# A change to a kernel

A Trainium2 kernel in raw Bass. Each change is traced through the code before it is run; then its result is given, and at the end why.

## The inputs

From the reference program:

~~~python
kernel_name = 'mk_cond_resid_d2_seqx_r2_319e91'
~~~

The reference program's inputs, by name, type and shape:

~~~text
x: float32 [8, 512, 2048]
itok_B_6_15: int32 [8]
itok_B_0_23: int32 [8]
L0_cond_base_weight: float32 [2048, 2048]
L0_cond_base_bias: float32 [2048]
L0_cond_lora_A_w: float32 [32, 16, 2048]
L0_cond_lora_B_w: float32 [32, 2048, 16]
L1_cond_W: float32 [2048, 2048]
L1_cond_b: float32 [2048]
L1_cond_lora_As: float32 [32, 2048, 16]
L1_cond_lora_Bs: float32 [32, 16, 2048]
~~~

## The kernel

This version passes the check below. Parts that the changes do not touch are left out, as marked.

~~~python
import concourse.bass as bass
from concourse import mybir
from contextlib import ExitStack
P = 128
PRODUCTS = (
    ("M5", ((0, 0), (0, 1)), +1, ((1, 1),), 0, (((0, 0), -1), ((0, 1), +1))),
    ("M3", ((0, 0),), 0, ((0, 1), (1, 1)), -1, (((0, 1), +1), ((1, 1), +1))),
    ("M2", ((1, 0), (1, 1)), +1, ((0, 0),), 0, (((1, 0), +1), ((1, 1), -1))),
    ("M4", ((1, 1),), 0, ((1, 0), (0, 0)), -1, (((0, 0), +1), ((1, 0), +1))),
    ("M1", ((0, 0), (1, 1)), +1, ((0, 0), (1, 1)), +1, (((0, 0), +1), ((1, 1), +1))),
    ("M7", ((0, 1), (1, 1)), -1, ((1, 0), (1, 1)), +1, (((0, 0), +1),)),
    ("M6", ((1, 0), (0, 0)), -1, ((0, 0), (0, 1)), +1, (((1, 1), +1),)),
)
NPROD = len(PRODUCTS)
M5, M3, M2, M4, M1, M7, M6 = range(NPROD)
UP = {M3: (1, 0, +1), M4: (0, 1, +1), M7: (0, 2, -1), M6: (1, 2, +1)}
# ... lines 17 to 19 left out
for late, early in ((M4, M3), (M6, M7)):
    for table in (UP_AFTER, B_SPLIT_AT, B_LOAD_AT):
        table[late] = table[early]
# ... lines 23 to 27 left out
def two_layer_lora_kernel(nc, x_t, ids0, ids1, w0_t, w1_t, bias0, bias1,
                          lora_a0, lora_a1, lora_b0, lora_b1, out_t):
    fp32, f32r, i32 = mybir.dt.float32, mybir.dt.float32r, mybir.dt.int32
# ... lines 31 to 33 left out
    BATCH, KT, _, T = x_t.shape
    MT = w0_t.shape[0]
    DIM = KT * P
    SLOTS, RANK, _ = lora_b0.shape
    MH = MT // 2
    KH = KT // 2
    KS = KH // 2
    SW = KS * P
    R2 = 2 * RANK
    QUADS = P // R2
    TT = T // P
    STEPS = MH * 2
    RAW = 4
    RAW2 = 3
    RING = 3
    XRING = 10
    XS = 3
    BANKS = 4
    B_PLACES = 4
    assert KT == MT and MH == 8 and KH == 8 and BATCH * RANK == P and R2 == 32 and TT == 4
    PRE = MT * P // (2 * T)
    NPL = PRE + BATCH // 2
# ... lines 56 to 58 left out
    PAIRS = [(2 * mp + mm, h) for mp in range(MH // 2) for h in range(2) for mm in range(2)]
    FOURS = [(4 * mq + mm, h) for mq in range(MH // 4) for h in range(2) for mm in range(4)]
    def order(q):
        return PAIRS if q == 0 else FOURS
    def freed(q, h):
        return max(j for j, (_, hh) in enumerate(order(q)) if hh == h)
# ... lines 65 to 70 left out
        pl, i = divmod(q, NPROD)
# ... lines 72 to 75 left out
    for i, pr in enumerate(PRODUCTS):
        for u, (blk, sign) in enumerate(pr[5]):
# ... lines 78 to 92 left out
        pl, i = divmod(q, NPROD)
        return ((pl - PRE) * len(UPS) + UPS.index(i)) * MH + m
    def b_units_at(g, table):
        out = []
        for q in (g // STEPS, g // STEPS + 1):
            if PRE * NPROD <= q < NQ and q % NPROD in UP:
                out += [(q, m) for m in range(MH) if q * STEPS + table[q % NPROD][m] == g]
# ... lines 100 to 113 left out
        pl, i = divmod(q, NPROD)
# ... lines 115 to 130 left out
    PARTS = [(pair, mg, at) for pair, ats in TURN_AT for mg, at in zip((0, 2, 1, 3), ats)]
    NPART = len(PARTS)
    PART_OF = {p[:2]: n for n, p in enumerate(PARTS)}
    PARTS_AT = {g: [n for n, p in enumerate(PARTS) if p[2] == g] for g in range(-1, STEPS)}
    PIN, PRAW = 4, 4
    PART_G_AT = [max(at + 2, 1) if n < NPART - 2 else at + 3 for n, (_, _, at) in enumerate(PARTS)]
    PART_ENDS = {max(n for n, p in enumerate(PARTS) if p[0] == pair): pair for pair, _, _ in PARTS}
# ... lines 138 to 149 left out
    with ctx:
# ... lines 151 to 156 left out
        def sem(name):
            return ctx.enter_context(nc.semaphore(name))
# ... lines 159 to 161 left out
        ag_t = nc.dram_tensor("ag_t", (BATCH, P, KT * RANK), fp32).ap()
        pb_t = nc.dram_tensor("pb_t", (3, BATCH, R2, DIM // 2), fp32).ap()
# ... lines 164 to 171 left out
        w_raw = sb("w_raw", [P, RAW, SW])
        w_second = sb("w_second", [P, RAW2, SW])
        w_hi = sb("w_hi", [P, RING, KS, P], f32r)
        w_lo = sb("w_lo", [P, RING, KS, P], f32r)
        a_split = sb("a_split", [P, KH, QUADS, R2], f32r)
        a_raw = sb("a_raw", [P, 2, KT, RANK])
        b_raw = sb("b_raw", [P, 2, P])
        b_split = sb("b_split", [P, 2, P], f32r)
        h_split = sb("h_split", [P, 2, T], f32r)
        q_half = sb("q_half", [P, T // 2])
# ... lines 182 to 184 left out
        h_bias = sb("h_bias", [P, BATCH])
        ids = sb("ids", [1, 2, BATCH], i32)
        def over(name, shape, dt, first, byte=0):
            return nc.alloc_sbuf_tensor_at(name, shape, dt, offset=home[first] + byte)
        K1 = 1024
        a_lo = over("a_lo", [P, KH, P], f32r, "a_raw")
        c_acc = over("c_acc", [P, 2, T], fp32, "h_split")
        b_half0 = over("b_half0", [P, KH * P], fp32, "a_raw")
        b_half1 = over("b_half1", [P, KH * P], fp32, "a_split")
        a1_raw = over("a1_raw", [P, BATCH, KT, RANK], fp32, "x_in", 16 * K1)
        b0_rows = over("b0_rows", [P, DIM], fp32, "c_out", 24 * K1)
        b0t_raw = over("b0t_raw", [P, KT, P], fp32, "c_out", 4 * K1)
        b0t_pair = over("b0t_pair", [P, 2, KT * (P + 2) + 32], f32r, "c_out", 12 * K1)
        b0t_lo, b0t_hi = (b0t_pair[:, i, 0:KT * (P + 2)].rearrange("p (k n) -> p k n", n=P + 2) for i in range(2))
        mask = over("mask", [P, P], fp32, "xop_hi", 18 * K1)
        e_bd = over("e_bd", [P, P], fp32, "xop_hi", 18 * K1 + 512)
        e_hi = over("e_hi", [P, P], f32r, "xop_hi", 19 * K1)
        e_lo = over("e_lo", [P, P], f32r, "xop_hi", 19 * K1 + 512)
        e_col = over("e_col", [P, 1], fp32, "q_half")
        b1_rows = over("b1_rows", [P, DIM], fp32, "x_in", 24 * K1)
        b1_hi = over("b1_hi", [P, DIM], f32r, "c_out", 4 * K1)
        b1_lo = over("b1_lo", [P, DIM], f32r, "x_in", 16 * K1)
        q_rows = over("q_rows", [P, DIM], fp32, "c_out", 24 * K1)
        qd_rows = over("qd_rows", [P, DIM // 2], fp32, "c_out", 12 * K1)
        b1d_rows = over("b1d_rows", [P, DIM // 2], fp32, "xop_lo", 16 * K1)
        a1_hi = over("a1_hi", [P, KT, BATCH, RANK], f32r, "x_in", 32 * K1)
        a1_lo = over("a1_lo", [P, KT, BATCH, RANK], f32r, "x_in", 40 * K1)
        w0_part = over("w0_part", [P, PIN, 4, 2 * P], fp32, "x_in")
        v_part = over("v_part", [P, PRAW, 2, SW], fp32, "c_out", 32 * K1)
        vp_hi = over("vp_hi", [P, 2, 2, SW], f32r, "c_out", 48 * K1)
        vp_lo = over("vp_lo", [P, 2, 2, SW], f32r, "c_out", 56 * K1)
        g_row = [over("g_row0", [P, T], fp32, "h_split"), over("g_row1", [P, T], fp32, "w_second", 4 * K1),
                 over("g_row2", [P, T], fp32, "w_second"), over("g_row3", [P, T], fp32, "w_second", 2 * K1)]
        ag = over("ag", [P, BATCH, KT, RANK], fp32, "c_out", 32 * K1)
        x_pre = over("x_pre", [P, 4, TT, KH, P], fp32, "x_in")
        c_pre = over("c_pre", [P, 4, TT, KH, P], fp32, "c_out")
# ... lines 221 to 226 stand in the diff
        t_bank = x_sum[0:2]
        part_bank = [acc[2], x_sum[2]]
        part_g = acc[3]
        ident_made = sem("ident_made")
        mask_made = sem("mask_made")
        h_bias_zero = sem("h_bias_zero")
        b0_loaded = sem("b0_loaded")
        b1_loaded = sem("b1_loaded")
        a1_loaded = sem("a1_loaded")
        t_filled = sem("t_filled")
        t_copied = sem("t_copied")
# ... lines 238 to 260 left out
        part_stored = [sem(f"part_stored{i}") for i in range(PRAW)]
        vp_hi_ready = sem("vp_hi_ready")
        vp_lo_ready = sem("vp_lo_ready")
        gp_done = sem("gp_done")
        gp_copied = sem("gp_copied")
# ... lines 266 to 271 stand in the diff
        w_summed = sem("w_summed")
        w_hi_ready = sem("w_hi_ready")
        w_lo_ready = sem("w_lo_ready")
        x_loaded = [sem(f"x_loaded{b}") for b in range(4)]
        u_diag_added = sem("u_diag_added")
# ... lines 277 to 284 left out
        a_pre_summed = sem("a_pre_summed")
# ... lines 286 to 305 left out
        def block_no(half, th):
            return half * 2 + th
        def as_tiles(ap):
            return ap.rearrange("p (o n) -> p o n", o=TT)
# ... lines 310 to 317 left out
        def x_tile(q, which, k):
            dh, th = PRODUCTS[q % NPROD][3][which]
            return x_of(q // NPROD, block_no(dh, th), k)
        def b_home(bu):
            n = bu % B_PLACES
# ... lines 323 to 332 stand in the diff
            return (pl * 2 + (1 - th) + 1) * TT
        def c_diag_count(blk, m):
            return ((0, 1), (0, 0), (1, 0), (1, 1)).index(blk) * TT + m % TT + 1
        U_DIAG_AT = {(0, M5, 10): (0, 1), (0, M3, 1): (0, 0), (0, M6, 3): (1, 1), (1, M2, 2): (1, 0)}
# ... lines 337 to 344 left out
        def slot_free_step(n):
            q, k = divmod(n, KH)
            return q * STEPS + freed(q, k // KS) + 1
# ... lines 348 to 353 left out
        def a_copies(v, which):
            half = a_half(v) if v % 2 else 1 - a_half(v)
            return (a_raw[:, which, half * KH:(half + 1) * KH, :].rearrange("p k (o r) -> p k o r", o=1)
                    .broadcast_to([P, KH, QUADS, RANK]))
# ... lines 358 to 373 left out
        def quarters_at(g, table):
            out = []
            for q in (g // STEPS - 1, g // STEPS):
                pl, i = divmod(q, NPROD)
                if 0 <= pl < PRE and i in table:
                    out += [(pl * 2 + 1 - DOWN[i][0], e) for e, at in enumerate(table[i]) if q * STEPS + at == g]
# ... lines 380 to 384 left out
        def q_home(u, e):
            at = q_place(u, e)
            return q_acc[:, at - 1, :] if at else q_half[:, :]
        def wait_all_stored(eng, units):
            for place in range(3):
                eng.wait_ge(p_stored[place], q_uses(place, units, 0) * 16)
# ... lines 391 to 395 left out
        def scale_at(g):
            q, j = divmod(g, STEPS)
            pl, i = divmod(q, NPROD)
            for n, (_, at, slots) in enumerate(C_ADD[pl] if pl < PRE else ()):
# ... lines 400 to 407 left out
        def _(sp):
            def load_part(n):
# ... lines 410 to 412 left out
                sp.dma_start(w0_part[:, n % PIN, :, :],
                             w0_t[mg * KS:(mg + 1) * KS, :, 2 * pair * P:(2 * pair + 2) * P].rearrange("m p n -> p m n")
                             ).then_inc(part_loaded[n % PIN], 16)
            def store_part(n):
                pair, mg, _ = PARTS[n]
                sp.wait_ge(part_copied, 2 * n + 2)
                sp.dma_start(v_t[2 * pair:2 * pair + 2, :, mg * SW:(mg + 1) * SW].rearrange("d p n -> p d n"),
                             v_part[:, n % PRAW, :, :]).then_inc(part_stored[n % PRAW], 16)
            def adapter_of(layer, b):
                return sp.value_load(ids[0:1, layer, b:b + 1], min_val=0, max_val=SLOTS - 1)
            def load_w(s):
# ... lines 424 to 438 left out
                oh, dh = PRODUCTS[i][1][0]
                col = (dh * KH + h * KS) * P
                sp.dma_start(w_raw[:, r, :], w_t[oh * MH + m, :, col:col + SW]).then_inc(wa_loaded[r], 16)
            def load_x(pl, half, th, k):
                b = block_no(half, th)
# ... lines 444 to 451 stand in the diff
            def load_a_pre(v):
                sp.wait_ge(down_done, v)
                if v == 1:
                    sp.wait_ge(b0t_stored, 16)
                half = a_half(v) if v % 2 else 0
                n = KH * P
                sp.dma_start(b_half0[:, :], b0t_t[:, half * n:(half + 1) * n]).then_inc(a_pre_loaded, 16)
                if v % 2 == 0:
                    sp.dma_start(b_half1[:, :], b0t_t[:, n:]).then_inc(a_pre_loaded, 16)
            def load_a(u):
# ... lines 462 to 468 left out
                sp.dma_start(a_raw[:, 0, :, :], lora_a0[bass.ds(adapter_of(0, b), 1), :, :]
                             .rearrange("o p (k r) -> (o p) k r", r=RANK)).then_inc(a_loaded, 16)
                sp.dma_start(a_raw[:, 1, :, :], ag_t[b, :, :].rearrange("p (k r) -> p k r", r=RANK)
                             ).then_inc(a_loaded, 16)
            def load_b(q, m):
                pl, i = divmod(q, NPROD)
                bu = b_unit(q, m)
                th, rows, _ = UP[i]
                if bu == 0:
# ... lines 478 to 480 left out
                    sp.wait_ge(b1_stored, BATCH * 16)
                if bu >= B_PLACES:
                    sp.wait_ge(b_lo_ready, bu - B_PLACES + 1)
                sp.dma_start(b_home(bu),
                             pb_t[rows, 2 * (pl - PRE) + th:2 * (pl - PRE) + th + 1, :, m * P:(m + 1) * P]
                             .broadcast_to([QUADS, R2, P])).then_inc(b_loaded[bu % B_PLACES], 16)
# ... lines 487 to 508 left out
            def store_p(u, e):
# ... lines 510 to 515 left out
                else:
                    dst = pb_t[2 if diff else pl, :, 0:RANK, col:col + T // 2]
                sp.dma_start(dst, q_home(u, e)).then_inc(p_stored[q_place(u, e)], 16)
            def store(q, m):
                pl, i = divmod(q, NPROD)
                for u, (blk, _) in enumerate(PRODUCTS[i][5]):
                    if FINAL[blk] == (i, u):
                        oh, th = blk
                        b = block_no(oh, th)
                        sp.wait_ge(c_updated, upd_count(q, m, u))
                        if pl < PRE:
                            if by_columns(pl, b) and m % 2 == 0:
                                continue
                            if oh == pl and m // TT == th:
                                sp.wait_ge(c_diag_done, c_diag_count(blk, m))
                            o, row = (2 * pl + th) * TT, (oh * MH + m) * P
                            if by_columns(pl, b):
                                src = c_pre[:, b, :, m - 1:m + 1, :].rearrange("p o m n -> p o (m n)")
                                row -= P
                            else:
                                src = as_tiles(c_out[:, b, m, :])
                            sp.dma_start(wc_t[o:o + TT, :, row:(oh * MH + m + 1) * P].rearrange("o p n -> p o n"), src
                                         ).then_inc(out_stored[b], 16)
# ... lines 539 to 557 stand in the diff
                sp.dma_start(bias[:, l, :], bias_d).then_inc(bias_loaded, 16)
            for n in PARTS_AT[-1]:
                store_part(n)
            for g in range(NG):
                q, j = divmod(g, STEPS)
                pl, i = divmod(q, NPROD)
                s = g + 6
                for n in PARTS_AT.get(g - 1, []) if g > 0 else []:
                    if n + PIN < NPART:
                        load_part(n + PIN)
# ... lines 568 to 578 stand in the diff
                if g == 5:
                    sp.wait_ge(t_copied, E_USE + 1)
                    sp.dma_start(hb_t.rearrange("(p o) -> p o", o=1), e_col[:, :]).then_inc(h_bias_stored, 16)
                if g == 7:
                    sp.wait_ge(t_filled, T_USES)
                    sp.wait_ge(b1d_ready, 1)
                if g in (7, 8):
                    for k in range(4 * (g - 7), 4 * (g - 7) + 4):
                        load_x(0, 0, 1, k)
                if g == 9:
# ... lines 589 to 591 left out
                    sp.dma_start(pb_t[2, :, RANK:R2, :], b1d_rows[:, :]).then_inc(small_stored, 16)
                if q == M1 and j < BATCH:
                    sp.dma_start(pb_t[0:2, j, RANK:R2, :].rearrange("h r n -> r h n"),
                                 lora_b1[bass.ds(adapter_of(1, j), 1), :, :].rearrange("o r (h n) -> (o r) h n", h=2)
                                 ).then_inc(b1_stored, 16)
                if g == 10:
                    sp.wait_ge(h_bias_stored, 16)
                    sp.wait_ge(h_bias_zero, 1)
                    for quad in (0, 2, 3):
                        sp.dma_start(h_bias[quad * R2 + RANK:(quad + 1) * R2, :],
                                     hb_t.rearrange("(b r) -> r b", r=RANK),
                                     allow_slow_non_contiguous=True).then_inc(h_bias_loaded, 16)
                if q == M3 and j < 2:
                    sp.wait_ge(part_filled, 2 * NPART)
                    for k in range(4 * j, 4 * j + 4):
                        load_x(0, 0, 0, k)
# ... lines 608 to 611 left out
                if q == M3 and j in X_BY_A1_LO + X_BY_A1_TWICE:
# ... lines 613 to 615 left out
                    load_x(0, 1, 0, k)
# ... lines 617 to 620 left out
                if pl + 1 < NPL and i == M7 and j >= 2 and (j % 2 == 0 or j == 15):
                    load_x(pl + 1, 1, 1, (j - 1) // 2)
                if pl + 1 < NPL and i == M6:
                    for n in range(2 * KH):
                        if j == 2 + n * 14 // 16:
                            load_x(pl + 1, 0, 1 - n // KH, n % KH)
                if pl > 0 and i == M3 and j == 0:
                    sp.wait_ge(c_scaled, min(pl, PRE) * 2 * KT)
                if pl > 0 and i == M3 and j % 2 == 0:
                    load_x(pl, 1, 0, j // 2)
# ... lines 631 to 651 left out
            for b in range(4):
                sp.wait_ge(out_stored[b], stores(b, NPL) * 16)
        @block.gpsimd
        def _(pool):
            nc.gpsimd.memset(ident[:, :], 1.0).then_inc(ident_made, 1)
# ... lines 657 to 662 stand in the diff
                                    base=0, channel_multiplier=1).then_inc(mask_made, 1)
# ... lines 664 to 669 stand in the diff
                if s >= RAW:
# ... lines 671 to 676 stand in the diff
                    part = slice(4 * n, 4 * n + 4)
                    nc.gpsimd.tensor_tensor(a1_twice[:, part, :, :], f(a1_hi[:, part, :, :]), f(a1_lo[:, part, :, :]),
                                            ALU.add).then_inc(a1_summed, 1)
                    pool.wait_ge(a1_summed, 2 * n + 1)
                    nc.gpsimd.tensor_tensor(a1_twice[:, part, :, :], a1_twice[:, part, :, :], a1_twice[:, part, :, :],
                                            ALU.add).then_inc(a1_summed, 1)
                for m in range(KH):
                    pool.wait_ge(c_updated, upd_count(M5, m, th))
                    pool.wait_ge(x_loaded[th], KH * 16)
                    pool.wait_ge(u_diag_added, u_diag_count(0, th))
                    nc.gpsimd.tensor_tensor(c_of(0, th, m), c_of(0, th, m), x_of(0, th, m),
                                            ALU.add).then_inc(resid_added, 1)
            for s in range(STEPS, NG):
                sign = PRODUCTS[s // STEPS % NPROD][2]
                if is_sum_w(s):
# ... lines 692 to 694 left out
                    nc.gpsimd.tensor_tensor(w_raw[:, r, :], w_raw[:, r, :], w_second[:, n % RAW2, :],
                                            ALU.add if sign > 0 else ALU.subtract).then_inc(w_summed, 1)
        @block.scalar
        def _(act_e):
            def copy_part(n, mm):
                act_e.wait_ge(part_filled, 2 * n + mm + 1)
                if n >= PRAW and mm == 0:
# ... lines 702 to 706 left out
                nc.scalar.activation(v_part[:, n % PRAW, mm, :], part_bank[mm][:, :], ACT.Copy).then_inc(part_copied, 1)
# ... lines 708 to 718 left out
            def w_split_hi(s):
                r = s % RAW
                if is_sum_w(s):
                    act_e.wait_ge(w_summed, SUM_STEPS[s + 1])
                else:
                    act_e.wait_ge(wa_loaded[r], wa_count(s))
                if s >= RING:
                    act_e.wait_ge(step_done, s - RING + 1)
                nc.scalar.activation(flat(w_hi[:, s % RING, :, :]), w_raw[:, r, :], ACT.Copy).then_inc(w_hi_ready, 1)
            def x_split_hi(q, k):
                n = q * KH + k
                if n >= XRING:
                    act_e.wait_ge(step_done, slot_free_step(n - XRING))
                if len(PRODUCTS[q % NPROD][3]) == 2:
                    ns = n_sums(q) + k
# ... lines 734 to 740 stand in the diff
                act_e.wait_ge(down_done, v)
                if v < PRE * 4:
                    if v % 2 == 0:
                        act_e.wait_ge(a_pre_summed, v // 2 + 1)
                    else:
# ... lines 746 to 753 left out
                for which in range(2):
                    nc.scalar.activation(a_split[:, :, :, which * RANK:(which + 1) * RANK], a_copies(v, which),
                                         ACT.Copy).then_inc(a_hi_ready, 1)
            def b_split_hi(q, m):
# ... lines 758 to 761 left out
                nc.scalar.activation(b_split[:, bu % 2, :], b_home(bu), ACT.Copy,
                                     scale=float(UP[q % NPROD][2])).then_inc(b_hi_ready, 1)
# ... lines 764 to 774 left out
            def load_second(s):
# ... lines 776 to 780 left out
                oh, dh = PRODUCTS[i][1][1]
# ... lines 782 to 787 left out
                        act_e.wait_ge(out_stored[b], stores(b, PRE if i == M2 else 1) * 16)
                if n >= RAW2:
                    act_e.wait_ge(w_summed, STEPS + n - RAW2 + 1)
                else:
                    act_e.wait_ge(g_turned, GROUPS)
# ... lines 793 to 819 stand in the diff
                if g + 2 < NG:
                    w_split_hi(g + 2)
                load_second(g + 2 + RAW2)
                for n in parts_split(g)[:1]:
                    split_part_hi(n)
# ... lines 825 to 829 left out
                for n in PARTS_AT.get(g, []) if g > 0 else []:
                    for mm in range(2):
                        copy_part(n, mm)
                if g == 2:
                    act_e.wait_ge(t_copied, 4)
                    act_e.wait_ge(bias_loaded, 32)
                    nc.scalar.activation(b0t_hi[:, :, 0:P], b0t_raw[:, :, :], ACT.Copy).then_inc(b0t_hi_ready, 1)
                    nc.scalar.activation(b0t_hi[:, :, P:], bias[:, 0, :].rearrange("p (k o) -> p k o", o=1)
                                         .broadcast_to([P, KT, 2]), ACT.Copy).then_inc(b0t_hi_ready, 1)
# ... lines 839 to 845 stand in the diff
                if g == 4:
                    act_e.wait_ge(e_masked, 1)
                    nc.scalar.activation(e_hi[:, :], e_bd[:, :], ACT.Copy).then_inc(e_hi_ready, 1)
                for b in b_units_at(g, B_SPLIT_AT):
                    b_split_hi(*b)
                for qq, k in x_tiles_at(g, X_HI_AT, X_SPLIT_FIRST):
                    x_split_hi(qq, k)
# ... lines 853 to 857 left out
        def _(dve):
# ... lines 859 to 869 left out
            def x_add(q, k):
                if len(PRODUCTS[q % NPROD][3]) == 2:
# ... lines 872 to 881 left out
                    nc.vector.tensor_tensor(shaped(q // NPROD, x_sum[x_bank(ns)][:, :]), x_tile(q, 0, k), x_tile(q, 1, k),
                                            ALU.add if sign > 0 else ALU.subtract).then_inc(x_summed, 1)
            def x_split_lo(q, k):
                n = q * KH + k
                dve.wait_ge(x_hi_ready, n + 1)
                if len(PRODUCTS[q % NPROD][3]) == 2:
                    src = shaped(q // NPROD, x_sum[x_bank(n_sums(q) + k)][:, :])
                else:
                    src = x_tile(q, 0, k)
                lo, hi = (shaped(q // NPROD, xop[:, n % XRING, :]) for xop in (xop_lo, xop_hi))
                nc.vector.tensor_tensor(lo, src, f(hi),
                                        ALU.subtract).then_inc(x_lo_ready, 1)
            def a_add(v):
                if v < PRE * 4:
                    if v % 2 == 0:
                        dve.wait_ge(a_pre_loaded, a_pre_count(v))
                        nc.vector.tensor_tensor(b_half0[:, :], b_half0[:, :], b_half1[:, :], ALU.add
# ... lines 899 to 901 left out
                if w % 2 == 0:
                    other = (1 - a_half(v)) * KH
                    dve.wait_ge(a_loaded, (w // 2 + 1) * 32)
                    nc.vector.tensor_tensor(a_raw[:, :, other:other + KH, :], a_raw[:, :, 0:KH, :], a_raw[:, :, KH:KT, :],
                                            ALU.add).then_inc(a_summed, 1)
            def a_split_lo(v):
# ... lines 908 to 912 left out
                half = a_half(v) if v % 2 else 1 - a_half(v)
                nc.vector.tensor_tensor(a_split[:, :, 1, :].rearrange("p k (t r) -> p t k r", t=2),
                                        a_raw[:, :, half * KH:(half + 1) * KH, :],
                                        f(a_split[:, :, 0, :]).rearrange("p k (t r) -> p t k r", t=2),
                                        ALU.subtract).then_inc(a_lo_ready, 1)
            def b_split_lo(q, m):
                bu = b_unit(q, m)
                rows = slice(3 * R2, P)
                dve.wait_ge(b_hi_ready, bu + 1)
                nc.vector.scalar_tensor_tensor(b_split[rows, bu % 2, :], b_home(bu)[rows, :],
                                               float(UP[q % NPROD][2]), f(b_split[rows, bu % 2, :]),
                                               ALU.mult, ALU.subtract).then_inc(b_lo_ready, 1)
            def h_split_lo(pl, th):
                u = h_unit(pl, th) - PRE * 2
                b = 2 * (pl - PRE) + th
                rows = slice(2 * R2, 3 * R2)
                dve.wait_ge(h_hi_ready, u + 1)
                nc.vector.scalar_tensor_tensor(h_split[rows, th, :], h_acc[rows, :], h_bias[rows, b:b + 1],
                                               f(h_split[rows, th, :]), ALU.add, ALU.subtract
                                               ).then_inc(h_lo_ready, 1)
            def p_add(u, e):
# ... lines 934 to 941 left out
                else:
                    nc.vector.tensor_tensor(quarter, part, quarter, ALU.add).then_inc(p_added, 1)
            def scale_c(n):
                pl, r = divmod(n, 2 * KT)
                second, first = r // KT, r % KT == 0
                (half, th), _, _ = C_ADD[pl][r // KH]
                k = r % KH
                tile = half * KH + k
# ... lines 950 to 954 left out
                    if second:
                        for place in (1, 2):
                            dve.wait_ge(p_stored[place], (pl + 1) * 16)
                    nc.vector.memset(c_acc[:, th, :], 0.0).then_inc(c_zeroed, 1)
                    dve.wait_ge(c_zeroed, pl * 2 + second + 1)
# ... lines 960 to 966 stand in the diff
                nc.vector.scalar_tensor_tensor(acc_t, x_of(pl, block_no(half, th), k),
                                               bias[:, 0, tile:tile + 1], acc_t,
                                               ALU.mult, ALU.add).then_inc(c_scaled, 1)
            def c_reduce(n):
                pl, second = divmod(n, 2)
                tile = (2 * pl + 1 - second) * TT
                dve.wait_ge(c_turned, n + 1)
                nc.vector.tensor_reduce(c_bias[:, tile:tile + TT], as_tiles(h_acc[:, :]), AXIS.X, ALU.add
                                        ).then_inc(c_reduced, 1)
                dve.wait_ge(c_reduced, n + 1)
                nc.vector.tensor_tensor(c_bias[:, tile:tile + TT], c_bias[:, tile:tile + TT],
                                        bias[:, 1, tile:tile + TT], ALU.add).then_inc(c_biased, 1)
            def add_u_diagonal(pl, th):
# ... lines 980 to 986 stand in the diff
                if i in UP and pl >= PRE:
                    dve.wait_ge(up_done, b_unit(q, m) + 1)
                else:
                    dve.wait_ge(step_done, q * STEPS + finished(q, m) + 1)
# ... lines 991 to 1001 left out
                for u, (blk, sign) in enumerate(PRODUCTS[i][5]):
                    oh, th = blk
                    b = block_no(oh, th)
                    c = c_of(pl, b, m)
                    turn = TOUCHES[blk].index((i, u, sign))
                    if turn == 0 and pl > 0:
                        dve.wait_ge(out_stored[b], stores(b, pl) * 16)
                    if q == M5:
                        nc.vector.tensor_scalar(c, bank, float(sign), None, ALU.mult).then_inc(c_updated, 1)
# ... lines 1011 to 1017 stand in the diff
                        old = c
                        i_old, u_old, _ = TOUCHES[blk][turn - 1]
                        dve.wait_ge(c_updated, upd_count(pl * NPROD + i_old, m, u_old))
                        if (q, blk) == (M3, (0, 1)):
# ... lines 1022 to 1024 left out
                    if pl >= PRE and BIAS_AT[blk] == (i, u):
                        col = oh * MH + m
                        nc.vector.scalar_tensor_tensor(c, bank, c_bias[:, col:col + 1], old,
                                                       ALU.add, ALU.add).then_inc(c_updated, 1)
                    elif sign > 0:
                        nc.vector.tensor_tensor(c, bank, old, ALU.add).then_inc(c_updated, 1)
                    else:
                        nc.vector.tensor_tensor(c, old, bank, ALU.subtract).then_inc(c_updated, 1)
                    if pl < PRE and FINAL[blk] == (i, u) and oh == pl and m // TT == th:
# ... lines 1034 to 1049 stand in the diff
            for k in range(KS, KH):
                x_split_lo(0, k)
            for g in range(NG + 4):
                q, j = divmod(g, STEPS)
                pl, i = divmod(q, NPROD)
# ... lines 1055 to 1066 left out
                if g == 2:
                    dve.wait_ge(t_copied, 4)
                    nc.vector.tensor_tensor(b_half0[:, :], flat(b0t_raw[:, 0:KH, :]), flat(b0t_raw[:, KH:KT, :]),
                                            ALU.add).then_inc(a_pre_summed, 1)
                if g == 3:
                    dve.wait_ge(b0t_hi_ready, 2)
                    dve.wait_ge(bias_loaded, 32)
                    nc.vector.tensor_tensor(b0t_lo[:, :, P:], bias[:, 0, :].rearrange("p (k o) -> p k o", o=1)
                                            .broadcast_to([P, KT, 2]), f(b0t_hi[:, :, P:]),
# ... lines 1076 to 1078 left out
                if g == 4:
                    a_split_lo(0)
                    dve.wait_ge(b1_hi_ready, 1)
                    nc.vector.tensor_tensor(b1_lo[:, :], b1_rows[:, :], f(b1_hi[:, :]),
# ... lines 1083 to 1088 left out
                    nc.vector.tensor_scalar(e_col[:, :], bank[:, P:P + 1], 2.0, None, ALU.mult).then_inc(e_added, 1)
                    dve.wait_ge(e_added, 2)
                    nc.vector.tensor_tensor(e_bd[:, :], bank[:, hi:hi + P], e_bd[:, :], ALU.add).then_inc(e_added, 1)
                    nc.vector.scalar_tensor_tensor(e_col[:, :], bank[:, hi + P:hi + P + 1], 2.0, e_col[:, :],
                                                   ALU.mult, ALU.add).then_inc(t_copied, 1)
                    dve.wait_ge(e_added, 3)
                    nc.vector.tensor_tensor(e_bd[:, :], e_bd[:, :], mask[:, :], ALU.mult).then_inc(e_masked, 1)
                if g == 5:
# ... lines 1097 to 1099 left out
                    nc.vector.tensor_tensor(b1d_rows[:, :], b1_rows[:, DIM // 2:], b1_rows[:, 0:DIM // 2],
# ... lines 1101 to 1109 left out
                if q == M3 and j in AG_AT:
# ... lines 1111 to 1116 left out
                    nc.vector.tensor_tensor(
                        ag[:, :, 4 * n:4 * n + 4, :], a1_twice[:, 4 * n:4 * n + 4, :, :].rearrange("p i b r -> p b i r"),
                        x_sum[n % XS][:, :].rearrange("p (i b r) -> p b i r", i=4, b=BATCH),
                        ALU.add).then_inc(ag_added, 1)
# ... lines 1121 to 1127 left out
                for qq, k in x_tiles_at(g, X_LO_AT, X_SPLIT_FIRST):
                    if k >= 2:
                        x_split_lo(qq, k)
                for qq, k in x_tiles_at(g, X_SUM_AT, X_SUM_FIRST):
                    x_add(qq, k)
                for qq, k in x_tiles_at(g, X_LO_AT, X_SPLIT_FIRST):
                    if k < 2:
                        x_split_lo(qq, k)
# ... lines 1136 to 1147 left out
        def _(pe):
            def turn(n, tiles):
# ... lines 1150 to 1152 left out
                for i, tile in enumerate(tiles):
# ... lines 1154 to 1157 left out
            def make_e():
# ... lines 1159 to 1163 left out
                for kt in range(KT):
                    nc.tensor.matmul(bank[:, 0:2 * n].rearrange("p (d n) -> p d n", d=2), cat(a1_hi, kt),
                                     b0t_pair[:, :, kt * n:(kt + 1) * n], start=(kt == 0), stop=False)
                    mm = nc.tensor.matmul(bank[:, n:2 * n], cat(a1_lo, kt), b0t_hi[:, kt, :],
                                          start=False, stop=(kt == KT - 1))
                mm.then_inc(t_filled, 1)
# ... lines 1170 to 1179 left out
            def turn_part(n, mm):
                bank = part_bank[mm]
                if mm == 0:
                    pe.wait_ge(part_loaded[n % PIN], (n // PIN + 1) * 16)
                if n > 0:
                    pe.wait_ge(part_copied, 2 * (n - 1) + mm + 1)
                for ml in range(KS):
                    last = nc.tensor.transpose(bank[:, ml * P:(ml + 1) * P],
                                               w0_part[:, n % PIN, ml, mm * P:(mm + 1) * P], ident[:, :])
                last.then_inc(part_filled, 1)
            def add_part_g(n):
# ... lines 1191 to 1196 left out
                first = n == min(m for m, p in enumerate(PARTS) if p[0] == pair)
                for ml in range(KS):
                    mt = mg * KS + ml
# ... lines 1200 to 1203 left out
                    mm = nc.tensor.matmul(out, cat(a1_hi, mt), vl, start=False, stop=(n in PART_ENDS and ml == KS - 1))
                mm.then_inc(gp_done, 1)
# ... lines 1206 to 1219 left out
            def down(q, ks):
# ... lines 1221 to 1224 left out
                for k in ks:
# ... lines 1226 to 1236 left out
                    if k == KS:
# ... lines 1238 to 1244 left out
                    mm = nc.tensor.matmul(h_acc[:, :], cols, xop_lo[:, n % XRING, :], start=False, stop=end)
                    if k == KH - 1:
                        mm.then_inc(down_done, 1)
# ... lines 1248 to 1255 left out
            def turn_c(n):
# ... lines 1257 to 1261 left out
                for i in range(TT):
                    last = nc.tensor.transpose(h_acc[:, i * P:(i + 1) * P],
                                               c_acc[:, 1 - second, i * P:(i + 1) * P], ident[:, :])
                last.then_inc(c_turned, 1)
            def keep_clock(n):
# ... lines 1267 to 1273 stand in the diff
            keep_clock(16)
# ... lines 1275 to 1281 stand in the diff
                    s = q * STEPS + j
                    bank = bank_of(q, m)
                    products = [n for n in range(NPART) if PART_G_AT[n] == s]
# ... lines 1285 to 1293 stand in the diff
                    pe.wait_ge(w_hi_ready, s + 1)
                    if h == 0:
                        if q == 0 and m < 2:
                            pass
                        elif q == 0:
# ... lines 1299 to 1304 left out
                            pe.wait_ge(gp_copied, len(PART_ENDS))
                        else:
                            qq, mm_ = divmod(q * MH + m - BANKS, MH)
                            pe.wait_ge(c_updated, evicted(qq, mm_))
# ... lines 1309 to 1315 stand in the diff
                    for k, place, kk in tiles:
                        turn_before(kk)
                        if first_use:
                            pe.wait_ge(x_hi_ready, q * KH + k + 1)
                        nc.tensor.matmul(bank[:, :], w_hi[:, s % RING, kk, :], xop_hi[:, place, :],
                                         start=(k == 0), stop=False)
                    for k, place, kk in tiles:
                        turn_before(KS + kk)
# ... lines 1324 to 1328 left out
                    for k, place, kk in tiles:
                        turn_before(2 * KS + kk)
                        mm = nc.tensor.matmul(bank[:, :], w_lo[:, s % RING, kk, :], xop_hi[:, place, :],
                                              start=False, stop=end and kk == KS - 1)
                    mm.then_inc(step_done, 1)
# ... lines 1334 to 1339 stand in the diff
                        turn_b0_rows(1)
                    if s == E_AFTER:
                        make_e()
                    if s in Q_AFTER:
                        for n in range(2):
# ... lines 1345 to 1348 left out
                    if i in DOWN and j in down_at:
                        down(q, range(0, KS) if j == down_at[0] else range(KS, KH))
# ... lines 1351 to 1356 left out
def kernel(x, itok_B_6_15, itok_B_0_23, L0_cond_base_weight, L0_cond_base_bias, L0_cond_lora_A_w,
# ... lines 1358 to 1369 left out
    arrays = {
        "x_t": np.asarray(x).reshape(batch, tokens, tiles, P).transpose(0, 2, 3, 1),
        "ids0": np.asarray(itok_B_6_15),
        "ids1": np.asarray(itok_B_0_23),
        "w0_t": w_tiles(L0_cond_base_weight),
        "w1_t": w_tiles(L1_cond_W),
# ... lines 1376 to 1379 left out
        "lora_a1": np.asarray(L1_cond_lora_As).reshape(slots, tiles, P, rank).transpose(0, 2, 1, 3)
                     .reshape(slots, P, tiles * rank),
        "lora_b0": np.asarray(L0_cond_lora_B_w).transpose(0, 2, 1),
        "lora_b1": np.asarray(L1_cond_lora_Bs),
# ... lines 1384 to 1393 left out
~~~

## The check

Each version is built for the chip and then run in the instruction-level simulator with its race detector on. The run must end, and the outputs must be finite and agree with the reference within bounds. A version can fail by a data race, a semaphore race, a deadlock, NaN or inf, wrong values, a read of memory that it has not written, or a refusal by the build. The simulator fills memory that was never written with NaN and refuses most reads of bytes that still belong to an earlier tile. The race detector takes semaphore waits and drains, with what follows from them, as order. Queue order serves between TensorE's matmuls and transposes, except in the row-tile case below; on another engine it does not order a compute instruction's write after an earlier compute instruction's read, whatever the distance. It also counts as data races, when nothing orders them, two engines on one PSUM bank and 32-partition quadrant, reads included; two matmuls from different row tiles of one tiling mode into one bank and quadrant; and two Pool instructions in which different Q7 cores both read or both write the same 16 partitions, the cores being counted from each operand's start partition. A wait on an engine's compute instruction covers its earlier compute instructions. Most reads of SBUF or PSUM bytes last written under another tensor's name are refused, padding included.

## Change 1, to the kernel above

~~~diff
--- before.py
+++ after.py
@@ -221,6 +221,9 @@
         q_acc = over("q_acc", [P, 2, T // 2], fp32, "h_split")
         a1_twice = over("a1_twice", [P, KT, BATCH, RANK], fp32, "x_in", 32 * K1)
         b_more = over("b_more", [P, 2, P], fp32, "q_half")
+        ids_rows = over("ids_rows", [P, 2], i32, "b_raw")
+        lane = over("lane", [P, 2], i32, "b_raw", 32)
+        gather = over("gather", [P, 2], i32, "b_raw", 64)
         acc = [pb(f"acc{i}") for i in range(BANKS)]
         x_sum = [pb(f"x_sum{i}") for i in range(XS)]
         h_acc = pb("h_acc")
@@ -266,6 +269,10 @@
         g_turned = sem("g_turned")
         resid_added = sem("resid_added")
         ids_loaded = sem("ids_loaded")
+        ids_rows_loaded = sem("ids_rows_loaded")
+        lane_made = sem("lane_made")
+        gather_made = sem("gather_made")
+        x_first = [sem(f"x_first{i}") for i in range(2)]
         bias_loaded = sem("bias_loaded")
         wa_loaded = [sem(f"wa_loaded{i}") for i in range(RAW)]
         wb_loaded = [sem(f"wb_loaded{i}") for i in range(RAW2)]
@@ -323,10 +330,16 @@
             return b_raw[:, n, :] if n < 2 else b_more[:, n - 2, :]
         def stores(b, pl):
             return sum(MH // 2 if by_columns(p, b) else MH for p in range(pl))
+        def wait_block(eng, pl, b):
+            if (pl, b) == (0, 3):
+                for half in range(2):
+                    eng.wait_ge(x_first[half], 16 * KS)
+            else:
+                eng.wait_ge(x_loaded[b], (pl + (b != 3)) * 16 * KH)
         def wait_x(eng, q, which):
             dh, th = PRODUCTS[q % NPROD][3][which]
             pl = q // NPROD
-            eng.wait_ge(x_loaded[block_no(dh, th)], (pl + 1) * 16 * KH)
+            wait_block(eng, pl, block_no(dh, th))
             if pl < PRE and dh == pl:
                 eng.wait_ge(u_diag_added, u_diag_count(pl, th))
         def u_diag_count(pl, th):
@@ -444,8 +457,9 @@
                 if pl < PRE:
                     o, kh = divmod(k, 2)
                     row = (half * KH + kh * KS) * P
+                    landed = x_first[kh] if (pl, b) == (0, 3) else x_loaded[b]
                     sp.dma_start(flat(x_pre[:, b, o, kh * KS:(kh + 1) * KS, :]),
-                                 w1_t[(2 * pl + th) * TT + o, :, row:row + SW]).then_inc(x_loaded[b], 16)
+                                 w1_t[(2 * pl + th) * TT + o, :, row:row + SW]).then_inc(landed, 16)
                 else:
                     sp.dma_start(x_in[:, b, k, :], x_t[2 * (pl - PRE) + th, half * KH + k, :, :]
                                  ).then_inc(x_loaded[b], 16)
@@ -539,19 +553,20 @@
                         else:
                             sp.dma_start(out_t[2 * (pl - PRE) + th, oh * MH + m, :, :], c_out[:, b, m, :]
                                          ).then_inc(out_stored[b], 16)
-            for l, ids_d in enumerate((ids0, ids1)):
-                sp.dma_start(ids[0:1, l, :], ids_d.rearrange("(o n) -> o n", o=1)).then_inc(ids_loaded, 16)
+            def load_a1(b):
+                sp.dma_start(a1_raw[:, b, :, :], lora_a1[bass.ds(adapter_of(1, b), 1), :, :]
+                             .rearrange("o p (k r) -> (o p) k r", r=RANK)).then_inc(a1_loaded, 16)
             for n in range(2):
                 load_part(n)
-            for k in range(KH):
-                load_x(0, 1, 1, k)
+            for o in range(TT):
+                load_x(0, 1, 1, 2 * o)
+            sp.wait_ge(ids_loaded, 32)
+            for b in range(BATCH // 2, BATCH):
+                load_a1(b)
             for n in range(2, PIN):
                 load_part(n)
-            sp.wait_ge(ids_loaded, 32)
-            for b in range(BATCH):
-                sp.dma_start(b0_rows[b * RANK:(b + 1) * RANK, :],
-                             lora_b0[bass.ds(adapter_of(0, b), 1), :, :].rearrange("o r n -> (o r) n")
-                             ).then_inc(b0_loaded, 16)
+            for o in range(TT):
+                load_x(0, 1, 1, 2 * o + 1)
             for n in PARTS_AT[-1]:
                 load_part(n + PIN)
             for l, bias_d in enumerate((bias0, bias1)):
@@ -568,11 +583,6 @@
                     store_part(n)
                 if STEPS <= s < NG:
                     load_w(s)
-                if g < 2:
-                    for b in range(4 * g, 4 * g + 4):
-                        sp.dma_start(b1_rows[b * RANK:(b + 1) * RANK, :],
-                                     lora_b1[bass.ds(adapter_of(1, b), 1), :, :].rearrange("o r n -> (o r) n")
-                                     ).then_inc(b1_loaded, 16)
                 if g == 2:
                     sp.wait_ge(t_copied, 4)
                     sp.dma_start(b0t_t[:, :], flat(b0t_raw[:, :, :])).then_inc(b0t_stored, 16)
@@ -657,6 +667,7 @@
             pool.wait_ge(ident_made, 1)
             nc.gpsimd.affine_select(ident[:, :], ident[:, :], [[-1, P]], ALU.is_equal, 0.0,
                                     base=0, channel_multiplier=1).then_inc(ident_made, 1)
+            nc.gpsimd.iota(lane[:, :], [[0, 2]], base=0, channel_multiplier=1).then_inc(lane_made, 1)
             nc.gpsimd.memset(mask[:, :], 2.0).then_inc(mask_made, 1)
             pool.wait_ge(mask_made, 1)
             nc.gpsimd.affine_select(mask[:, :], mask[:, :], [[-RANK, BATCH], [0, RANK]], ALU.is_ge, 0.0,
@@ -664,6 +675,11 @@
             pool.wait_ge(mask_made, 2)
             nc.gpsimd.affine_select(mask[:, :], mask[:, :], [[RANK, BATCH], [0, RANK]], ALU.is_ge, 0.0,
                                     base=RANK - 1, channel_multiplier=-1).then_inc(mask_made, 1)
+            def gather_rows(layer, rows, table, landed):
+                pool.wait_ge(gather_made, 1)
+                nc.gpsimd.indirect_dma_start(rows[:, :], None, table.rearrange("s r n -> (s r) n"),
+                                             bass.IndirectOffsetOnAxis(ap=gather[:, layer:layer + 1], axis=0)
+                                             ).then_inc(landed, 16)
             for s in range(STEPS):
                 (n0, n1), mm = sum_parts(s), s % 2
                 pool.wait_ge(part_copied, 2 * n1 + mm + 1)
@@ -671,6 +687,10 @@
                     pool.wait_ge(w_lo_ready, s - RAW + 1)
                 nc.gpsimd.tensor_tensor(w_raw[:, s % RAW, :], v_part[:, n0 % PRAW, mm, :],
                                         v_part[:, n1 % PRAW, mm, :], ALU.add).then_inc(w_summed, 1)
+                if s == 1:
+                    gather_rows(0, b0_rows, lora_b0, b0_loaded)
+                if s == 3:
+                    gather_rows(1, b1_rows, lora_b1, b1_loaded)
             for th in (1, 0):
                 for n in range(GROUPS) if th == 0 else ():
                     pool.wait_ge(gp_done, NPART)
@@ -734,7 +754,10 @@
                     act_e.wait_ge(x_summed, ns + 1)
                     src = shaped(q // NPROD, x_sum[x_bank(ns)][:, :])
                 else:
-                    wait_x(act_e, q, 0)
+                    if q == 0:
+                        act_e.wait_ge(x_first[k // KS], 16 * KS)
+                    else:
+                        wait_x(act_e, q, 0)
                     src = x_tile(q, 0, k)
                 nc.scalar.activation(shaped(q // NPROD, xop_hi[:, n % XRING, :]), src, ACT.Copy).then_inc(x_hi_ready, 1)
             def a_split_hi(v):
@@ -793,27 +816,33 @@
                 col = (dh * KH + h * KS) * P
                 act_e.dma_start(w_second[:, n % RAW2, :], w_source(pl)[oh * MH + m, :, col:col + SW]
                                 ).then_inc(wb_loaded[n % RAW2], 16)
+            for l, ids_d in enumerate((ids0, ids1)):
+                act_e.dma_start(ids[0:1, l, :], ids_d.rearrange("(o n) -> o n", o=1)).then_inc(ids_loaded, 16)
+            for l, ids_d in enumerate((ids0, ids1)):
+                act_e.dma_start(ids_rows[:, l:l + 1], ids_d.rearrange("(b o) -> b o", o=1)
+                                .broadcast_to([BATCH, RANK])).then_inc(ids_rows_loaded, 16)
             act_e.wait_ge(ident_made, 2)
             nc.scalar.activation(h_bias[:, :], ident[:, 0:BATCH], ACT.Copy, scale=0.0).then_inc(h_bias_zero, 1)
             act_e.wait_ge(ids_loaded, 32)
-            for b in range(BATCH):
+            for b in range(BATCH // 2):
                 slot = act_e.value_load(ids[0:1, 1, b:b + 1], min_val=0, max_val=SLOTS - 1)
                 act_e.dma_start(a1_raw[:, b, :, :], lora_a1[bass.ds(slot, 1), :, :]
                                 .rearrange("o p (k r) -> (o p) k r", r=RANK)).then_inc(a1_loaded, 16)
-            for s in range(2):
-                w_split_hi(s)
+            x_split_hi(0, 0)
+            w_split_hi(0)
+            for k in range(1, KS):
+                x_split_hi(0, k)
+            w_split_hi(1)
             for n in PARTS_AT[-1]:
                 split_part_hi(n)
-            for k in range(KS):
-                x_split_hi(0, k)
             act_e.wait_ge(a1_loaded, BATCH * 16)
             nc.scalar.activation(a1_hi[:, :, :, :], a1_raw[:, :, :, :].rearrange("p b k r -> p k b r"),
                                  ACT.Copy).then_inc(a1_hi_ready, 1)
-            for n, ks in zip(PARTS_AT[0], ((4, 5), (6, 7))):
+            for k in range(KS, KH):
+                x_split_hi(0, k)
+            for n in PARTS_AT[0]:
                 for mm in range(2):
                     copy_part(n, mm)
-                for k in ks:
-                    x_split_hi(0, k)
             for g in range(NG):
                 q, j = divmod(g, STEPS)
                 pl, i = divmod(q, NPROD)
@@ -839,7 +868,7 @@
                 if g == 3:
                     act_e.wait_ge(a_pre_summed, 1)
                     a_split_hi(0)
-                    act_e.wait_ge(b1_loaded, BATCH * 16)
+                    act_e.wait_ge(b1_loaded, 16)
                     act_e.wait_ge(b0t_stored, 16)
                     act_e.wait_ge(b0t_lo_ready, 2)
                     nc.scalar.activation(b1_hi[:, :], b1_rows[:, :], ACT.Copy).then_inc(b1_hi_ready, 1)
@@ -960,7 +989,7 @@
                 else:
                     dve.wait_ge(c_scaled, n)
                 if k == 0:
-                    dve.wait_ge(x_loaded[block_no(half, th)], (pl + 1) * 16 * KH)
+                    wait_block(dve, pl, block_no(half, th))
                     if half == pl:
                         dve.wait_ge(u_diag_added, u_diag_count(pl, th))
                 acc_t = as_tiles(c_acc[:, th, :])
@@ -980,7 +1009,7 @@
                 for t in range(TT):
                     tile = x_pre[:, block_no(pl, th), t, th * TT + t, :]
                     if t == 0:
-                        dve.wait_ge(x_loaded[block_no(pl, th)], (pl + 1) * 16 * KH)
+                        wait_block(dve, pl, block_no(pl, th))
                     nc.vector.tensor_tensor(tile, tile, ident[:, :], ALU.add).then_inc(u_diag_added, 1)
             def evict(q, m):
                 pl, i = divmod(q, NPROD)
@@ -1011,7 +1040,7 @@
                         continue
                     if turn == 0:
                         old = x_of(pl, b, m)
-                        dve.wait_ge(x_loaded[b], (pl + 1) * KH * 16)
+                        wait_block(dve, pl, b)
                         if oh == pl:
                             dve.wait_ge(u_diag_added, u_diag_count(pl, th))
                     else:
@@ -1034,16 +1063,22 @@
                         tile = c_pre[:, b, m % TT, m, :] if by_columns(pl, b) else c_out[:, b, m, m % TT * P:(m % TT + 1) * P]
                         dve.wait_ge(c_updated, upd_count(q, m, u))
                         nc.vector.tensor_tensor(tile, tile, ident[:, :], ALU.subtract).then_inc(c_diag_done, 1)
+            dve.wait_ge(lane_made, 1)
+            nc.vector.tensor_single_scalar(lane[:, :], lane[:, :], RANK - 1, ALU.bitwise_and).then_inc(lane_made, 1)
+            dve.wait_ge(lane_made, 2)
+            dve.wait_ge(ids_rows_loaded, 32)
+            nc.vector.scalar_tensor_tensor(gather[:, :], ids_rows[:, :], float(RANK), lane[:, :], ALU.mult, ALU.add
+                                           ).then_inc(gather_made, 1)
             for n in PARTS_AT[-1]:
                 for mm in range(2):
                     dve.wait_ge(part_filled, 2 * n + mm + 1)
                     nc.vector.tensor_copy(v_part[:, n, mm, :], part_bank[mm][:, :]).then_inc(part_copied, 1)
+            for k in range(KS):
+                x_split_lo(0, k)
             for s in range(2):
                 w_split_lo(s)
             for n in PARTS_AT[-1]:
                 split_part_lo(n)
-            for k in range(KS):
-                x_split_lo(0, k)
             dve.wait_ge(a1_hi_ready, 1)
             nc.vector.tensor_tensor(a1_lo[:, :, :, :], a1_raw[:, :, :, :].rearrange("p b k r -> p k b r"),
                                     f(a1_hi[:, :, :, :]), ALU.subtract).then_inc(a1_lo_ready, 1)
@@ -1267,7 +1302,7 @@
                 for _ in range(n):
                     nc.tensor.transpose(h_acc[:, 0:P], ident[:, :], ident[:, :])
             def turn_b0_rows(g):
-                pe.wait_ge(b0_loaded, BATCH * 16)
+                pe.wait_ge(b0_loaded, 16)
                 for n in range(2 * g, 2 * g + 2):
                     turn(n, [b0_rows[:, (4 * n + i) * P:(4 * n + i + 1) * P] for i in range(4)])
             pe.wait_ge(ident_made, 2)
@@ -1275,7 +1310,7 @@
             for n in PARTS_AT[-1]:
                 for mm in range(2):
                     turn_part(n, mm)
-            keep_clock(72)
+            keep_clock(20)
             for q in range(NQ):
                 pl, i = divmod(q, NPROD)
                 for j, (m, h) in enumerate(order(q)):
@@ -1285,9 +1320,9 @@
                     turns = [(n, mm) for n in PARTS_AT.get(s, []) for mm in range(2)]
                     behind = []
                     if s == 0:
-                        turns = turns[:2]
+                        turns = []
                     elif s == 1:
-                        turns, behind = [(PARTS_AT[0][1], mm) for mm in range(2)], turns
+                        turns, behind = [], turns
                     if s != 1:
                         for n in products:
                             add_part_g(n)
@@ -1309,7 +1344,7 @@
                     first_use = j in (order(q).index((0, 0)), order(q).index((0, 1)))
                     end = h == 1 and (i not in UP or pl < PRE)
                     tiles = [(h * KS + kk, (q * KH + h * KS + kk) % XRING, kk) for kk in range(KS)]
-                    turn_at = {0: (), 2: (0, 6) if s > 1 else (10, 11), 4: (0, 3, 6, 9)}[len(turns)]
+                    turn_at = {0: (), 2: (0, 6), 4: (0, 3, 6, 9)}[len(turns)]
                     def turn_before(n):
                         if n in turn_at:
                             turn_part(*turns[turn_at.index(n)])
@@ -1334,6 +1369,9 @@
                     if s == 1:
                         for n in products:
                             add_part_g(n)
+                        for n in PARTS_AT[0]:
+                            for mm_ in range(2):
+                                turn_part(n, mm_)
                         turn_b0_rows(0)
                         for n, mm_ in behind:
                             turn_part(n, mm_)
~~~

### Trace

1. The diff, in order.
- Overlays `ids_rows`, `lane`, `gather`, each [128, 2] int32, at bytes 0, 32 and 64 of `b_raw`.
- Semaphores `ids_rows_loaded`, `lane_made`, `gather_made`, `x_first[0..1]`.
- `wait_block`: block 3 of plane 0 is counted on `x_first`; later block 3 counts drop by one plane.
- `load_x` picks `landed`.
- SP prologue: the ids loads leave, SP loads half of `a1_raw`, x loads come in two halves, and the b0 row loads go; the b1 row loads go from SP's loop (`g < 2`).
- Pool: `iota`, and two indirect DMAs after `s == 1` and `s == 3`.
- ACT: ids and ids_rows loads, half of `a1_raw`, reordered splits, and `b1_loaded` waited at 16.
- DVE: index arithmetic first, with x low splits before weight low splits.
- PE: `b0_loaded` waited at 16, `keep_clock(20)`, and the turns of `PARTS_AT[0]` moved behind step 1.

2. x counts. KS = 4, KH = 8. `load_x(0,1,1,2*o)` gives kh = 0, o = 0..3, so 4 DMAs bring `x_first[0]` to 64 = `16 * KS`. The odd k bring `x_first[1]` to 64. Tile k reads columns of half k // KS, and the split waits `x_first[k // KS]`, for k = 0, 3, 4, 7 alike. For block 3 at pl = 1 the wait is (1 + 0) * 128, and only plane 1's 8 DMAs have incremented `x_loaded[3]`. Blocks 0..2 keep (pl + 1) * 128. Closed.

3. Are the indices right? `iota` gives lane[p] = p, and `bitwise_and` with 15 gives p % 16. The ids source [8,1] broadcast to [8,16] holds 128 elements for `ids_rows[:, l:l+1]`, so partition 16b + r receives ids[b]. `gather` = 16 * id + r, exact in fp32. The table `"s r n -> (s r) n"` has that row. DVE waits `lane_made` 1, then 2, and `ids_rows_loaded` 32, the full count of two DMAs. Pool waits `gather_made` 1. `load_b` already feeds a [4,32,128] source into a [128,128] destination, so unequal ranks are taken. Values close.

4. a1 loads: ACT b = 0..3, SP b = 4..7, total 128 = `BATCH * 16`. Both read `ids` after `ids_loaded` 32, which ACT's queue feeds without a prior wait. Closed.

5. Can the new order deadlock? DVE copies parts 0 and 1 (part_copied 4). Pool sums s = 0, 1, and ACT does x 0, w 0, x 1..3, w 1. DVE `x_split_lo(0,3)` needs ACT's x 3, which needs w_summed 1, already possible. ACT then does the part splits, a1_hi and x 4..7, and waits for part_filled of `PARTS_AT[0]`. PE reaches those turns after steps 0 and 1, which need x 0..3, w 0..1, and the products of `PARTS_AT[-1]`; none needs the copies. The turns wait on part_copied from DVE's prologue and then from ACT's copies. `turn_b0_rows(0)` needs the first gather, issued after Pool's s = 1, independent of PE steps. No cycle.

6. Can ACT's part_copied increments meet waits meant for DVE's first four? ACT passes `w_split_hi(1)` first, hence Pool's s = 1, which waits part_copied for `sum_parts(1)`. The table of parts is left out; with M5 needing groups mg 0 and 2 that is parts 0 and 1, so count 4. Closed on that reading.

7. Row buffers. `b0_rows` lies at c_out 24..32K and `b1_rows` at x_in 24..32K. `a1_raw` takes x_in 16..24K, `w0_part` 0..16K, a1_hi and a1_lo 32..48K, and block 3 48..64K. No overlap while the rows are loading. PE waits `b0_loaded` 16, and ACT waits `b1_loaded` 16 before b1_hi. DVE's b1_lo waits b1_hi_ready. Closed.

8. The index tensors' home: who else owns those bytes? `a_raw` [P, 2, 16, 16] fp32 is 2048 bytes; `b_raw` [P, 2, P] follows it with 1024, then `b_split` with 1024. `b_half0` = `over("b_half0", [P, KH * P], fp32, "a_raw")` is 8 * 128 * 4 = 4096 bytes. With the buffers placed in declaration order it covers all three: bytes 2048..3071 of `b_half0` are `b_raw`. `gather` is at 2048 + 64. The same holds for `a_lo`.

9. When is `b_half0` first written? At DVE g == 2: `dve.wait_ge(t_copied, 4)` then `tensor_tensor(b_half0[:, :], ...)`. t_copied 4 follows the turns of `b0_rows`, hence `b0_loaded` 16, so the first gather has finished reading its column.

10. Does the second gather finish before that write? It is issued after Pool's s = 3 sum and reads `gather[:, 1:2]`; completion is `b1_loaded`. The printed waiter is ACT at g == 3, `act_e.wait_ge(b1_loaded, 16)`, after `act_e.wait_ge(a_pre_summed, 1)`, which is the very increment of the `b_half0` write. So that wait follows the write and cannot order it. Neither PE nor the t_copied chain touches `b1_loaded`.

11. Could Pool's later instructions order it? DVE may have passed a weight split depending on Pool's s = 4 sum; those lines are left out. That would order at most the issue. The Trainium skill's DMA page says the completion semaphore is the order a kernel author has, so the DMA's read of its offsets stays open until `b1_loaded`. If the read is booked on the issue alone, the hidden split could close it.

12. Later `load_b` into `b_raw` comes planes afterwards, behind PE and ACT work past both gathers. Closed.

13. Weighing. Counts, indices, prologue order and part turns close. The open place is the second gather's offset read in `b_raw` against the DVE write of `b_half0` over the same bytes, with no printed wait between them. A data race is the forecast. The doubt lies in buffer placement and in how the indirect read is booked.

Verdict before the run: it fails with a data race (chance of passing: 38 in 100).

### Result

The version failed with a data race.

~~~text
RaceCondition: Single-core race (core 0)
WRITE(b_half0_51) without proper synchronization with prior op READ(gather_86) that updates b1_loaded to 16, but this WRITE only waited on b1_loaded >= 0.
Prior Instruction I-2833 :  PL DMACopy out=[dt.float32@b1_rows_62_set:[[2048, 128], [1, 2048]]] in=[dt.float32@lora_b1_set:[[2048, 512], [1, 2048]], dt.int32@gather_86_set+1:[[2, 128], [1, 1]], R[Pool_last_index_2831]] queue=qPoolDynamic mode=Copy oob_is_err=True cce_op=AluOpType.bypass single_packet=False ant_dge_precooked=False  update:S[b1_loaded]+=16
Current Instruction I-9257 : DVE TensorTensor wait:S[t_copied]>=4 out=[dt.float32@b_half0_51_set:[[1024, 128], [1, 1024]]] in=[dt.float32@b0t_raw_55_set:[[2048, 128], [1, 1024]], dt.float32@b0t_raw_55_set+1024:[[2048, 128], [1, 1024]]] op=AluOpType.add  update:S[a_pre_summed]++1
~~~

## Trying a fix

Step 10 found this fault. The second gather, `I-2833`, reads `gather[:, 1:2]` until `b1_loaded` reaches 16; the `b_half0` write, `I-9257`, waits only `t_copied` 4. DVE needs `b1_loaded` at 16 before that write; ACT's wait at g == 3 comes too late.

~~~diff
--- before.py
+++ after.py
@@ -1102,4 +1102,5 @@
                 if g == 2:
                     dve.wait_ge(t_copied, 4)
+                    dve.wait_ge(b1_loaded, 16)
                     nc.vector.tensor_tensor(b_half0[:, :], flat(b0t_raw[:, 0:KH, :]), flat(b0t_raw[:, KH:KT, :]),
                                             ALU.add).then_inc(a_pre_summed, 1)
~~~

`b1_loaded` gets one increment of 16, so the wait counts the whole gather, and its chain through `gather_made` also covers DVE's reads of `ids_rows` and `lane`. No cycle shows: the gather needs Pool's s = 3 sum, fed by ACT's prologue copies and PE's turns behind step 1, not by `b_half0`. The remaining risk is a second fault that the first one hid, in left-out users of `b_raw` or in the reordered part turns. Chance of passing: 84 in 100.

The patched version passed the check.

The run confirms that the added wait closes this race with no deadlock and no second fault in the simulator; the patched version was not run on a chip. The patch cures the fault and keeps both gathers and their index tensors. It gives up the overlap of the `b_half0` sum with the landing of `b1_rows`. The forecast's path to Pool's s = 3 sum through ACT's copies rests on the left-out table of parts.

## Why change 1 failed

The deciding rule comes from the race detector's message: an indirect DMA's read of its offsets stays open until the overwriting engine knows the DMA complete, here by a wait on its completion semaphore, and a wait placed behind the overwriting instruction is no order for it. Before the change no index tensor lay in `b_raw`: the row loads took their slots through `value_load` from `ids`, so the overlay was harmless. Whether a chip could be harmed too was not run.

The trace in hindsight. Steps 8 to 10 decided it, and they hold.

The result settles both doubts of step 13. `b_raw` does lie under `b_half0`, and the indirect DMA's read of `gather` is held against `b1_loaded`, so the left-out weight split considered in step 11 did not order it. Steps 5 and 6 rested on the left-out table of parts; the patched version ran to its end with that order unchanged.

To carry over. When an indirect DMA takes its indices from an overlaid scratch buffer, measure every other overlay that covers those bytes, whichever buffer it starts in, and check that its next write there is ordered after the completion of each DMA that reads those indices.
